# A change to a kernel

A Trainium2 kernel in raw Bass. Each change is traced through the code before it is run; then its result is given, and at the end why.

## The inputs

From the reference program:

~~~python
kernel_name = 'mk_adj_preln_d2_adj_256_a7e1ba'
~~~

The reference program's inputs, by name, type and shape:

~~~text
x: float32 [8, 2048, 256]
adj: int32 [2048, 2048]
L0_gnn_Wq: float32 [256, 256]
L0_gnn_bq: float32 [256]
L0_gnn_Wk: float32 [256, 256]
L0_gnn_bk: float32 [256]
L0_gnn_Wv: float32 [256, 256]
L0_gnn_bv: float32 [256]
L0_gnn_Wo: float32 [256, 256]
L0_gnn_bo: float32 [256]
L0_gnn_gamma: float32 [256]
L0_gnn_beta: float32 [256]
L1_gnn_W: float32 [256, 256]
L1_gnn_a: float32 [128]
~~~

## The kernel

This version passes the check below. Parts that the changes do not touch are left out, as marked.

~~~python
import math
import concourse.bass as bass
from concourse import mybir
from contextlib import ExitStack
ALU = mybir.AluOpType
ACT = mybir.ActivationFunctionType
AX_X = mybir.AxisListType.X
F32 = mybir.dt.float32
F16 = mybir.dt.float16
I32 = mybir.dt.int32
U8 = mybir.dt.uint8
RMAX = bass.bass_isa.ReduceOp.max
P = 128
IW = 512
CHUNK = 256
CLIP = 10.0
EPS = 1e-5
ALPHA = 0.2
BEHIND = 2
LAG = 2
EBUF = 8
# ... lines 22 to 28 stand in the diff
    D = F // 4
    PAIRS = F // (2 * D)
    IB = N // IW
# ... lines 32 to 37 stand in the diff
    G_B = G_QK + G_QK + G_V
    J_B = G_WO + G_TR
    T_IB, T_PR, T_B = NT, IB * NT, PAIRS * IB * NT
    C_IB, C_PR, C_B = NCH, IB * NCH, PAIRS * IB * NCH
    CUT_FIRST, CUT_OTHER = (set(), {1, 3, 5, 7, 9, 11, 13}), {3, 7, 11}
    ADD_FIRST, ADD_OTHER = ({NCH - 1}, {NCH - 1}), set(range(NCH)) - {1, 3, 5}
    assert all(NT - 1 not in s for s in (*CUT_FIRST, CUT_OTHER))
    assert all(NCH - 1 in s for s in (*ADD_FIRST, ADD_OTHER)) and BEHIND <= JC
# ... lines 46 to 54 left out
        before = ib * len(other) + len([t for t in other if t <= upto])
# ... lines 56 to 64 left out
    with ExitStack() as ctx_:
        def sb(name, shape, dt):
            return ctx_.enter_context(nc.sbuf_tensor(name, shape, dt))
        def sem(name):
            return ctx_.enter_context(nc.semaphore(name))
        mask = sb("a_mask", [P, NT, N], U8)
        h = sb("a_h", [P, NT, F], F32)
        xr = sb("a_xr", [P, NT, F], F32)
        o = sb("a_o", [P, NT, F], F32)
        hT = sb("a_hT", [P, KT, N], F32)
        v = sb("a_v", [P, NT, F], F32)
        ctxT = sb("a_ctxT", [P, PAIRS, N], F32)
        q_st = sb("a_q_st", [P, 2, N], F16)
        kh_st = sb("a_kh_st", [P, 2, N], F16)
        kl_st = sb("a_kl_st", [P, 2, N], F16)
        e = sb("a_e", [P, EBUF, 2, IW], F32)
        q_hi, q_lo, k_hi, k_lo = (e[:, EBUF // 2 + i, :, :].rearrange("p a n -> p (a n)").bitcast(F16)
                                  for i in range(4))
        wq, wk = sb("a_wq", [P, KT, F], F32), sb("a_wk", [P, KT, F], F32)
        wv, wo = sb("a_wv", [P, KT, F], F32), sb("a_wo", [P, KT, F], F32)
        bq_c, bk_c = sb("a_bq", [P, PAIRS], F32), sb("a_bk", [P, PAIRS], F32)
        bv_r, bo_r = sb("a_bv", [P, F], F32), sb("a_bo", [P, F], F32)
        gamma_r, beta_r = sb("a_gamma", [P, F], F32), sb("a_beta", [P, F], F32)
        both = sb("a_both", [P, 2, 2, IW], F32)
# ... lines 89 to 93 left out
        part = sb("a_part", [P, IW], F32)
        ident = sb("a_ident", [P, P], F32)
        ones = sb("a_ones", [P, D], F32)
        stats = sb("a_stats", [P, NT, 6], F32)
        mv = sb("a_mv", [P, NT, 2], F32)
        rstd_x, shift_x = sb("a_rstd_x", [P, NT], F32), sb("a_shift_x", [P, NT], F32)
        rstd_r, shift_r = sb("a_rstd_r", [P, NT], F32), sb("a_shift_r", [P, NT], F32)
        rstd_o = sb("a_rstd_o", [P, NT], F32)
        sc = ctx_.enter_context(nc.psum_tensor("a_sc", [P, 4, IW], F32))
        num = ctx_.enter_context(nc.psum_tensor("a_num", [P, 2, IW], F32))
        den = ctx_.enter_context(nc.psum_tensor("a_den", [P, IW], F32))
        pj = ctx_.enter_context(nc.psum_tensor("a_pj", [P, IW], F32))
# ... lines 106 to 111 stand in the diff
        x1_stored = sem("a_x1_stored")
        stats_made = sem("a_stats_made")
        waited = sem("a_waited")
        mv_ready = sem("a_mv_ready")
        pool_step = sem("a_pool_step")
        rstd_ready = sem("a_rstd_ready")
        shift_ready = sem("a_shift_ready")
# ... lines 119 to 141 left out
        ln_ready = sem("a_ln_ready")
        inverse_ready = sem("a_inverse_ready")
        chunk_free = sem("a_chunk_free")
        ctx_added = sem("a_ctx_added")
        ctx_done = sem("a_ctx_done")
        post_step = sem("a_post_step")
        out_ready = sem("a_out_ready")
# ... lines 149 to 154 stand in the diff
            return b * G_B + G_FIRST
        def g_qk_next(b):
            return b * G_B + G_FIRST + G_QK
        def g_v_next(b):
            return b * G_B + G_FIRST + G_QK + G_QK
        def j_wo(b):
            return b * J_B - G_WO
        def j_tr(b, first):
            return 0 if first else b * J_B
        @block.sync
        def _(sp):
            sp.dma_start(h[:], rows_of(x, 0)).then_inc(x_in, 16)
            for w, src in ((wq, wqT), (wk, wkT), (wv, wvT), (wo, woT)):
                sp.dma_start(w[:], src.rearrange("(k p) n -> p k n", p=P)).then_inc(weights_in, 16)
            for c, src in ((bq_c, bq), (bk_c, bk), (bv_c, bv_cols)):
# ... lines 170 to 179 stand in the diff
                    mine = slice(hd * D, (hd + 1) * D)
                    for dst, src in ((kh_st, k_hi), (kl_st, k_lo)):
                        sp.dma_start(dst[0:D, hd, :], src[mine, :]).then_inc(k_stacked, 16)
                        sp.dma_start(dst[D:P, hd, :], src[mine, :]).then_inc(k_stacked, 16)
                for cols, free, done in ((slice(0, IW), IB + 1, q_begun), (slice(IW, N), 2 * IB, q_stacked)):
                    sp.wait_ge(group_free, g + 4 + free)
                    for hd in range(2):
                        mine = slice(hd * D, (hd + 1) * D)
                        sp.dma_start(q_st[0:D, hd, cols], q_hi[mine, cols]).then_inc(done, 16)
                        sp.dma_start(q_st[D:P, hd, cols], q_lo[mine, cols]).then_inc(done, 16)
            def store(b):
                sp.wait_ge(out_ready, b + 1)
                sp.sem_inc(waited, 1)
                sp.dma_start(rows_of(x1, b), o[:]).then_inc(x1_stored, 16)
# ... lines 194 to 216 left out
        def _(pool):
            pool.memset(ident[:], 0.0).then_inc(pool_step, 1)
            pool.memset(ones[:], 1.0).then_inc(const_ready, 1)
# ... lines 220 to 226 left out
            def make_rstd(k, rstd):
                pool.wait_ge(mv_ready, k + 1)
                pool.sem_inc(waited, 1)
                nc.gpsimd.tensor_scalar(rstd[:], mv[:, :, 1], EPS, None, ALU.add).then_inc(pool_step, 1)
                pool.wait_ge(pool_step, k + 3)
                nc.gpsimd.tensor_tensor(rstd[:], rstd[:], half_neg.broadcast_to([P, NT]), ALU.pow).then_inc(rstd_ready, 1)
            def batch(b, first, nxt):
# ... lines 234 to 238 left out
                nc.gpsimd.tensor_tensor(o[:], o[:], spread(bo_r[:], NT), ALU.add).then_inc(bias_added, 1)
                nc.gpsimd.tensor_tensor(xr[:], xr[:], spread(beta_r[:], NT), ALU.add).then_inc(bias_added, 1)
# ... lines 241 to 247 left out
        def _(act):
            nc.scalar.preload_act_table_set("natural_log_exp_and_others")
            act.sem_inc(ln_ready, 1)
            def make_h(t):
                nc.scalar.activation(h[:, t, :], h[:, t, :], ACT.Relu, bias=shift_x[:, t:t + 1],
                                     scale=rstd_x[:, t:t + 1]).then_inc(h_ready, 1)
            def make_o(t):
                nc.scalar.activation(o[:, t, :], xr[:, t, :], ACT.Relu, bias=shift_r[:, t:t + 1],
                                     scale=rstd_r[:, t:t + 1]).then_inc(o_ready, 1)
            def high_halves(first, pr):
                for g in range(G_QK):
                    to, bias = ((k_hi, bk_c), (q_hi, bq_c))[g // IB]
                    act.wait_ge(group_ready, first + g + 1)
                    nc.scalar.activation(to[:, (g % IB) * IW:(g % IB + 1) * IW], sc[:, g % 4, :], ACT.Identity,
                                         bias=bias[:, pr:pr + 1]).then_inc(hi_ready, 1)
            def invert(done):
                act.wait_ge(den_made, done + 3)
                act.wait_ge(ctx_added, done + 1)
                nc.scalar.activation(part[:], den[:], ACT.Ln, bias=lo_sum).then_inc(ln_ready, 1)
                act.wait_ge(ln_ready, done + 2)
                nc.scalar.activation(part[:], part[:], ACT.Exp, scale=-1.0).then_inc(inverse_ready, 1)
# ... lines 269 to 272 left out
            def scale_v_sums(b):
                act.wait_ge(v_sum_ready, b + 1)
                for pr in range(PAIRS):
                    last = nc.scalar.activation(v_sum[:, pr, :], den[:, pr * NCH:(pr + 1) * NCH], ACT.Identity,
                                                bias=bv_lo[:, pr:pr + 1], scale=LO)
                last.then_inc(v_sum_made, 1)
            def attend(b, pr, nxt):
                t0, c0 = b * T_B + pr * T_PR, b * C_B + pr * C_PR
                def block_of(ib, first):
                    for jt in range(NT):
# ... lines 283 to 287 left out
                        nc.scalar.activation(e[:, jt % EBUF, :, :], sc[:, 2 * (jt % 2):2 * (jt % 2) + 2, :],
                                             ACT.Exp, scale=float(D) ** -0.5).then_inc(exp_ready, 1)
# ... lines 290 to 316 left out
                    high_halves(g_qk_next(b), 0)
                    scale_v_sums(b + 1)
            act.wait_ge(shift_ready, 1)
            for t in range(NT):
                make_h(t)
            act.wait_ge(weights_in, 176)
            high_halves(G_TR, 0)
# ... lines 324 to 330 stand in the diff
        @block.vector
        def _(dve):
            dve.sem_inc(group_free, 4)
            dve.sem_inc(chunk_free, 2)
            dve.sem_inc(ctx_added, 1)
            dve.sem_inc(behind_free, 1)
            def stats_of(src, t):
# ... lines 338 to 344 left out
            def make_shift(k):
                dve.wait_ge(rstd_ready, k + 1)
                nc.vector.scalar_tensor_tensor(shift_x[:], mv[:, :, 0], -1.0, rstd_x[:], ALU.mult,
                                               ALU.mult).then_inc(shift_ready, 1)
# ... lines 349 to 351 left out
            def move_hT(first):
                for g in range(G_TR):
                    dve.wait_ge(group_ready, first + g + 1)
                    nc.vector.tensor_copy(hT[:, g % KT, (g // KT) * IW:(g // KT + 1) * IW],
                                          sc[:, g % 4, :]).then_inc(group_free, 1)
            def low_half(first, g, pr, halves):
                hi, lo, bias = ((k_hi, k_lo, bk_c), (q_hi, q_lo, bq_c))[g // IB]
                cols = slice((g % IB) * IW, (g % IB + 1) * IW)
                dve.wait_ge(hi_ready, halves + g + 1)
                nc.vector.scalar_tensor_tensor(lo[:, cols], sc[:, g % 4, :], bias[:, pr:pr + 1],
                                               hi[:, cols], ALU.add, ALU.subtract).then_inc(group_free, 1)
            def move_v(first, g):
                dve.wait_ge(group_ready, first + g + 1)
                nc.vector.tensor_tensor(v[:, 2 * g:2 * g + 2, :], sc[:, g % 4, :].rearrange("p (a f) -> p a f", a=2),
                                        spread(bv_r[:], 2), ALU.add).then_inc(group_free, 1)
# ... lines 367 to 369 left out
            def weigh(b, pr, at, ib, jt):
# ... lines 371 to 377 left out
                nc.vector.scalar_tensor_tensor(slot, slot, HI - LO, spread(mask[:, jt, bass.ds(ib * IW, IW)], 2),
                                               ALU.min, ALU.mult).then_inc(p_ready, 1)
            def add_tiles(at, done, jt):
                dve.wait_ge(p_ready, at + 1)
                dve.wait_ge(den_made, done + 1)
                nc.vector.tensor_tensor(both[:, (jt // JC) % 2, :, :], e[:, (jt - 1) % EBUF, :, :], e[:, jt % EBUF, :, :],
                                        ALU.add).then_inc(both_ready, 1)
            def normalise(done, pr, c, cols, fresh):
                dve.wait_ge(p_used, EBUF + JC * (done + 1))
                dve.wait_ge(inverse_ready, done + 1)
                nc.vector.scalar_tensor_tensor(part[:], num[:, c % 2, :], v_sum[:, pr, c:c + 1],
                                               part[:], ALU.add, ALU.mult).then_inc(chunk_free, 1)
# ... lines 390 to 392 left out
                else:
                    nc.vector.tensor_tensor(cols, cols, part[:], ALU.add).then_inc(ctx_added, 1)
            def add_context(b, g, j):
                dve.wait_ge(behind_ready, j + 1)
                rows = o[:, 2 * g:2 * g + 2, :]
                nc.vector.tensor_tensor(rows, pj[:].rearrange("p (a f) -> p a f", a=2), rows,
                                        ALU.add).then_inc(behind_free, 1)
# ... lines 400 to 403 left out
            def move_hT_group(g, j):
                dve.wait_ge(behind_ready, j + 1)
                nc.vector.tensor_copy(hT[:, g % KT, (g // KT) * IW:(g // KT + 1) * IW], pj[:]).then_inc(behind_free, 1)
            def centre(t):
                nc.vector.scalar_tensor_tensor(o[:, t, :], o[:, t, :], mv[:, t, 0:1], gamma_r[:], ALU.subtract,
                                               ALU.mult).then_inc(post_step, 1)
            def finish(b, t):
                dve.wait_ge(post_step, b * NT + t + 1)
                return nc.vector.scalar_tensor_tensor(o[:, t, :], o[:, t, :], rstd_o[:, t:t + 1], xr[:, t, :],
                                                      ALU.mult, ALU.add)
            def attend(b, pr, first_b, nxt):
                t0, c0 = b * T_B + pr * T_PR, b * C_B + pr * C_PR
                end_last = pr == 0 and not first_b
                def block_of(ib, first, last):
                    for jt in range(NT):
                        if jt % JC == 0 and not (first and jt < LAG * JC):
                            c = jt // JC - LAG
                            cols = ctxT[:, pr, bass.ds((ib if c >= 0 else ib - 1) * IW, IW)]
# ... lines 422 to 459 left out
                for c in range(NCH - LAG, NCH):
                    normalise(c0 + C_PR - NCH + c, pr, c, ctxT[:, pr, N - IW:N], False)
# ... lines 462 to 491 left out
            dve.wait_ge(x_in, 16)
            for t in range(NT):
                stats_of(h, t)
            aggregate(0)
            make_shift(0)
            dve.wait_ge(shift_ready, 1)
            keep()
# ... lines 499 to 504 stand in the diff
                low_half(G_TR, g, 0, 0)
# ... lines 506 to 511 stand in the diff
            with dve.Fori(1, B - 1) as b:
                batch(b, False, True)
            batch(B - 1, False, False)
        @block.tensor
        def _(pe):
            pe.wait_ge(const_ready, 4)
            pe.sem_inc(p_used, EBUF)
# ... lines 519 to 521 left out
            def transpose_h(first, tiles):
                for g in range(G_TR):
                    group(first + g)
                    pe.wait_ge(h_ready, tiles + 4 * (g // KT) + 4)
# ... lines 526 to 530 left out
            def project_qk(first, pr, groups):
                for g in groups:
                    group(first + g)
                    w = (wk, wq)[g // IB]
                    for kt in range(KT):
                        last = nc.tensor.matmul(sc[:, g % 4, :], w[:, kt, pr * P:(pr + 1) * P],
                                                hT[:, kt, (g % IB) * IW:(g % IB + 1) * IW],
                                                start=(kt == 0), stop=(kt == KT - 1))
                    last.then_inc(group_ready, 1)
            def project_v(first):
                for g in range(G_V):
                    group(first + g)
                    for k in range(2):
                        t = 2 * g + k
                        for kt in range(KT):
                            last = nc.tensor.matmul(sc[:, g % 4, k * F:(k + 1) * F], hT[:, kt, t * P:(t + 1) * P],
                                                    wv[:, kt, :], start=(kt == 0), stop=(kt == KT - 1))
                    last.then_inc(group_ready, 1)
            def project_context(g, j):
                pe.wait_ge(behind_free, j + 1)
                for k in range(2):
                    t = 2 * g + k
                    for pr in range(PAIRS):
                        last = nc.tensor.matmul(pj[:, k * F:(k + 1) * F], ctxT[:, pr, t * P:(t + 1) * P],
                                                wo[:, pr, :], start=(pr == 0), stop=(pr == PAIRS - 1))
                last.then_inc(behind_ready, 1)
            def transpose_next(g, j):
                pe.wait_ge(behind_free, j + 1)
                for k in range(4):
                    last = nc.tensor.transpose(pj[:, k * P:(k + 1) * P],
                                               h[:, 4 * (g // KT) + k, (g % KT) * P:(g % KT + 1) * P], ident[:])
                last.then_inc(behind_ready, 1)
            def score(ib, jt):
                rows = slice(jt * P, (jt + 1) * P)
                for hd in range(2):
                    out = sc[:, 2 * (jt % 2) + hd, :]
                    q = q_st[:, hd, bass.ds(ib * IW, IW)]
                    nc.tensor.matmul(out, kh_st[:, hd, rows], q, start=True, stop=False)
                    last = nc.tensor.matmul(out, kl_st[:, hd, rows], q, start=False, stop=True)
                last.then_inc(scores_ready, 1)
            def sum_v(b):
                pe.wait_ge(h_summed, b + 1)
                for pr in range(PAIRS):
                    for kt in range(KT):
                        last = nc.tensor.matmul(den[:, pr * NCH:(pr + 1) * NCH], wv[:, kt, pr * P:(pr + 1) * P],
                                                h_sum[:, kt, :], start=(kt == 0), stop=(kt == KT - 1))
                last.then_inc(v_sum_ready, 1)
            def apply(at, done, jt, pr, inc):
# ... lines 579 to 582 left out
                for hd in range(2):
                    last = nc.tensor.matmul(num[hd * D:(hd + 1) * D, c, :],
                                            v[:, jt, pr * P + hd * D:pr * P + (hd + 1) * D],
# ... lines 586 to 588 left out
            def sum_added(done, c, added):
                pe.wait_ge(both_ready, added)
                pe.wait_ge(ln_ready, done + 1)
                for hd in range(2):
                    last = nc.tensor.matmul(den[hd * D:(hd + 1) * D, :], ones[:], both[:, c % 2, hd, :],
                                            start=True, stop=True)
                last.then_inc(den_made, 1)
            def sum_tiles(at, done, jt):
                pe.wait_ge(p_ready, at + 1)
                pe.wait_ge(ln_ready, done + 1)
                for k in range(JC):
                    for hd in range(2):
                        last = nc.tensor.matmul(den[hd * D:(hd + 1) * D, :], ones[:],
# ... lines 602 to 661 left out
            transpose_h(0, 0)
            pe.wait_ge(weights_in, 176)
            pe.wait_ge(group_free, G_TR + 4)
            project_qk(G_TR, 0, range(G_QK))
            project_v(G_TR + G_QK)
            sum_v(0)
            batch(0, True, True)
# ... lines 669 to 675 stand in the diff
    HW = 2 * IW
    FX = F + 2 * HEADS
    NH = KT * N // HW
    TB = NH * NT
    PB = 4
    TK = IW // P
# ... lines 682 to 687 stand in the diff
    for n in range(NH):
        for k in range(G_END):
            behind[n * NT + 2 + k].append(("end", n - 1, k))
    for i, t in enumerate((31, 32, 33, 37)):
        behind[t] += [("prep", 2 * i), ("prep", 2 * i + 1)]
    for i in range(G_PJ // 2):
        behind[38 + i] += [("prep", G_TR + 2 * i), ("prep", G_TR + 2 * i + 1)]
# ... lines 695 to 697 left out
    with ExitStack() as ctx_:
        def sb(name, shape, dt):
            return ctx_.enter_context(nc.sbuf_tensor(name, shape, dt))
        def sem(name):
            return ctx_.enter_context(nc.semaphore(name))
        mask = sb("b_mask", [P, NT, N], U8)
        hv = sb("b_hv", [P, NT, F], F32)
        u = sb("b_u", [P, NT, F], F32)
        hT = sb("b_hT", [P, KT, N], F32)
        sd = sb("b_sd", [P, NT, 2 * HEADS], F32)
        g32 = sb("b_g32", [P, NT, HEADS, 32], F32)
        r = sb("b_r", [P, HEADS, N], F32)
        p = sb("b_p", [P, PB, 2, HW], F32)
        xr = sb("b_xr", [P, 2, 2 * TK, P], F32)
        num_s = sb("b_num_s", [P, 2, 2, IW], F32)
        den_s = sb("b_den_s", [P, 2, IW], F32)
        y = sb("b_y", [P, 2 * TK, P], F32)
        neg = sb("b_neg", [P, 2 * TK, P], F32)
        wx = sb("b_wx", [P, KT, FX], F32)
# ... lines 717 to 726 stand in the diff
        q, q_next = sb("b_q", [P, HEADS, NT], F32), sb("b_q_next", [P, HEADS, NT], F32)
# ... lines 728 to 734 stand in the diff
        rstd, shift = sb("b_rstd", [P, NT], F32), sb("b_shift", [P, NT], F32)
        num = ctx_.enter_context(nc.psum_tensor("b_num", [P, 2, 2, IW], F32))
# ... lines 737 to 746 stand in the diff
        wx_ready = sem("b_wx_ready")
        x_in = sem("b_x_in")
        xr_in = [sem("b_xr_in0"), sem("b_xr_in1")]
        out_stored = [sem("b_out_stored0"), sem("b_out_stored1")]
        stats_made = sem("b_stats_made")
        waited = sem("b_waited")
        mv_ready = sem("b_mv_ready")
# ... lines 754 to 757 left out
        prep_free = sem("b_prep_free")
# ... lines 759 to 773 left out
        end_free = sem("b_end_free")
# ... lines 775 to 779 left out
        def groups_of(first, nxt):
            return [g for g in order if (nxt or g[0] == "end") and not (first and g[:2] == ("end", -1))]
        def bank_of(first, nxt):
            begin = G_PREP if first else G_PREP + len(groups_of(True, True))
            assert len(groups_of(False, True)) % 2 == 0
            return {g: (begin + i) % 2 for i, g in enumerate(groups_of(first, nxt))}
        def last_banks():
            used = G_PREP + len(groups_of(True, True)) + len(groups_of(False, False))
            return [(used + k) % 2 for k in range(G_END)]
        def batches(eng, batch):
            batch(0, True, True)
# ... lines 791 to 800 stand in the diff
            rows = dram[bass.ds(b, 1), (n % 2) * HW:(n % 2 + 1) * HW, (n // 2) * P:(n // 2 + 1) * P]
            return rows.rearrange("a (t p) f -> p (a t) f", p=P)
        @block.sync
        def _(sp):
# ... lines 805 to 814 stand in the diff
                sp.dma_start(s_dram, s_rows[:]).then_inc(s_out, 16)
                sp.wait_ge(s_out, 16 * b + 16)
                sp.sem_inc(waited, 1)
            def spread_s(b, heads):
                for hd in heads:
                    row = s_dram[hd * NT:(hd + 1) * NT, :].rearrange("(a t) p -> a (t p)", a=1)
                    sp.dma_start(r[:, hd, :], row.broadcast_to([P, N])).then_inc(s_in[hd], 16)
            def load_part(b, n, first):
# ... lines 823 to 825 left out
                sp.dma_start(xr[:, n % 2, :, :], part_of(x1, b, n)).then_inc(xr_in[n % 2], 16)
# ... lines 827 to 830 left out
            def batch(b, first, nxt):
# ... lines 832 to 836 left out
                if nxt:
                    sp.wait_ge(u_ready[1], b + 1)
                    sp.sem_inc(waited, 1)
                    sp.dma_start(hv[:], rows_of(x1, b + 1)).then_inc(x_in, 16)
# ... lines 841 to 863 left out
        def _(pool):
            pool.memset(ident[:], 0.0).then_inc(pool_step, 1)
            pool.memset(half_neg[:], -0.5).then_inc(pool_step, 1)
            pool.memset(ones[:], 1.0).then_inc(const_ready, 1)
# ... lines 868 to 871 left out
            with pool.Fori(0, B) as b:
                pool.wait_ge(mv_ready, b + 1)
                pool.sem_inc(waited, 1)
                nc.gpsimd.tensor_scalar(var_eps[:], mv[:, :, 1], EPS, None, ALU.add).then_inc(pool_step, 1)
# ... lines 876 to 881 left out
        def _(act):
            nc.scalar.preload_act_table_set("natural_log_exp_and_others")
            def make_h(b):
                act.wait_ge(shift_ready, b + 1)
                for t in range(NT):
                    nc.scalar.activation(hv[:, t, :], hv[:, t, :], ACT.Relu, bias=shift[:, t:t + 1],
                                         scale=rstd[:, t:t + 1]).then_inc(h_ready, 1)
            def move_group(b, k, bank):
                act.wait_ge(prep_ready, b * G_PREP + k + 1)
                if k < G_TR:
                    nc.scalar.activation(hT[:, k % KT, (k // KT) * IW:(k // KT + 1) * IW], pj[:, bank, :],
                                         ACT.Copy).then_inc(prep_free, 1)
                elif k < G_TR + G_PJ:
                    nc.scalar.activation(hv[:, k - G_TR, :], pj[:, bank, 0:F], ACT.Copy)
                    nc.scalar.activation(sd[:, k - G_TR, :], pj[:, bank, F:FX], ACT.Copy).then_inc(prep_free, 1)
# ... lines 897 to 903 stand in the diff
                    d = sd[:, :, HEADS + hd]
                    nc.scalar.activation(g[:, hd, :], d, ACT.Exp, bias=top_g[:, hd:hd + 1], scale=ALPHA)
                    last = nc.scalar.activation(q_next[:, hd, :], d, ACT.Exp, bias=top_q[:, hd:hd + 1],
                                                scale=1.0 - ALPHA)
                last.then_inc(gq_ready, 1)
            def make_r(b, heads):
                for hd in heads:
# ... lines 911 to 913 left out
                    nc.scalar.activation(r[:, hd, :], r[:, hd, :], ACT.Exp, scale=ALPHA - 1.0).then_inc(r_ready, 1)
            def copy_sums(b, n):
                act.wait_ge(p_used, PB + (b * NH + n + 1) * NT)
                nc.scalar.activation(den_s[:, n % 2, :], den[:, n % 2, :], ACT.Copy).then_inc(sums_copied, 1)
                nc.scalar.activation(num_s[:, n % 2, :, :], num[:, n % 2, :, :], ACT.Copy).then_inc(sums_copied, 1)
# ... lines 919 to 949 left out
            for k in range(G_PREP):
# ... lines 951 to 957 left out
        def _(dve):
            def stats_of(t):
                nc.vector.bn_stats(stats[:, t, :], hv[:, t, :]).then_inc(stats_made, 1)
# ... lines 961 to 966 left out
            def make_shift(b):
                dve.wait_ge(rstd_ready, b + 1)
                nc.vector.scalar_tensor_tensor(shift[:], mv[:, :, 0], -1.0, rstd[:], ALU.mult,
                                               ALU.mult).then_inc(shift_ready, 1)
            def take_s(b):
                dve.wait_ge(prep_free, b * G_PREP + G_TR + G_PJ)
# ... lines 973 to 975 left out
            def scale_top(b):
                dve.wait_ge(top_ready, b + 1)
                nc.vector.tensor_scalar(top_g[:], top[:], -ALPHA, None, ALU.mult)
                nc.vector.tensor_scalar(top_q[:], top[:], ALPHA - 1.0, None, ALU.mult).then_inc(tops_scaled, 1)
            def make_u(b, hd):
                dve.wait_ge(gq_ready, b + 1)
                cols = slice(hd * D, (hd + 1) * D)
                gain = g[:, hd, :].rearrange("p (t z) -> p t z", z=1)
                nc.vector.tensor_tensor(u[:, :, cols], hv[:, :, cols], gain.broadcast_to([P, NT, D]), ALU.mult)
                last = nc.vector.tensor_copy(g32[:, :, hd, :], gain.broadcast_to([P, NT, 32]))
                if hd % 2:
                    last.then_inc(u_ready[hd // 2], 1)
            def weigh(b, n, jt):
                dve.wait_ge(p_used, b * TB + n * NT + jt + 1)
                cols = slice((n % 2) * HW, (n % 2 + 1) * HW)
                for k in range(2):
                    hd = 2 * (n // 2) + k
                    last = nc.vector.scalar_tensor_tensor(p[:, jt % PB, k, :], r[:, hd, cols], q[:, hd, jt:jt + 1],
                                                          mask[:, jt, cols], ALU.max, ALU.mult)
# ... lines 995 to 1004 stand in the diff
                    nc.vector.tensor_tensor(y[:, ib * TK:(ib + 1) * TK, :].rearrange("p k (a d) -> p k a d", a=2),
# ... lines 1006 to 1011 stand in the diff
                dve.wait_ge(neg_exp, m + 1)
                nc.vector.scalar_tensor_tensor(y[:], y[:], 0.0, neg[:], ALU.max, ALU.add).then_inc(elu_step, 1)
                dve.wait_ge(xr_in[n % 2], 16 * (2 * b + n // 2) + 16)
                dve.wait_ge(elu_step, m + 1)
                part = xr[:, n % 2, :, :]
                nc.vector.scalar_tensor_tensor(part, y[:], -1.0, part, ALU.add, ALU.add).then_inc(out_ready, 1)
            def batch(b, first, nxt):
# ... lines 1019 to 1023 left out
                for n in range(NH):
                    if n % 2 == 0:
                        dve.wait_ge(r_ready, b * HEADS + n + 2)
                    for jt in range(NT):
                        weigh(b, n, jt)
                        i = n * NT + jt
                        if i in (4, 5):
                            make_u(b, i - 2)
                        if jt == 6 and not (first and n == 0):
                            bb, nn = (b, n - 1) if n else (b - 1, 3)
# ... lines 1034 to 1039 stand in the diff
                                    dve.wait_ge(x_in, 16 * b + 32)
                                stats_of(i - 10)
                            if i == 26:
                                aggregate(b + 1)
                            if i == 28:
                                make_shift(b + 1)
                            if i == 49:
                                take_s(b + 1)
# ... lines 1048 to 1058 left out
            for kt in range(KT):
                for part in range(2):
                    if n:
                        dve.wait_ge(wa_step, 2 * n)
                    nc.vector.tensor_tensor(wa[:], wx[:, kt, 0:F].rearrange("p (h d) -> p h d", h=HEADS),
                                            spread(a_r[:, part * D:(part + 1) * D], HEADS), ALU.mult).then_inc(wa_step, 1)
                    dve.wait_ge(wa_step, 2 * n + 1)
                    nc.vector.reduce_sum(wx[:, kt, F + part * HEADS:F + (part + 1) * HEADS], wa[:],
                                         axis=AX_X).then_inc(wa_step, 1)
                    n += 1
            dve.wait_ge(wa_step, 2 * n)
# ... lines 1070 to 1085 stand in the diff
            finish_sums(B - 1, 3, last_banks())
            finish_elu(B - 1, 3)
        @block.tensor
        def _(pe):
            def prepare(b, k, bank):
                if k < G_TR:
                    pe.wait_ge(h_ready, b * NT + 4 * (k // KT) + 4)
                    for i in range(4):
                        t = 4 * (k // KT) + i
                        last = nc.tensor.transpose(pj[:, bank, i * P:(i + 1) * P],
                                                   hv[:, t, (k % KT) * P:(k % KT + 1) * P], ident[:])
                elif k < G_TR + G_PJ:
                    t = k - G_TR
                    if t == 0:
                        pe.wait_ge(prep_free, b * G_PREP + G_TR)
                    for kt in range(KT):
                        last = nc.tensor.matmul(pj[:, bank, 0:FX], hT[:, kt, t * P:(t + 1) * P], wx[:, kt, :],
                                                start=(kt == 0), stop=(kt == KT - 1))
                elif k == ROWS:
                    pe.wait_ge(s_c_ready, b + 1)
                    pe.sem_inc(waited, 1)
                    last = nc.tensor.transpose(pj[0:HEADS * NT, bank, 0:P], s_c[:].rearrange("p h t -> p (h t)"),
# ... lines 1108 to 1114 stand in the diff
                pe.wait_ge(sums_copied, 2 * (b * NH + n) + min(k, 1) + 1)
                src = den_s[:, n % 2, :] if k == 0 else num_s[:, n % 2, k - 1, :]
                for i in range(TK):
                    last = nc.tensor.transpose(pj[:, bank, i * P:(i + 1) * P], src[:, i * P:(i + 1) * P], ident[:])
                last.then_inc(end_ready, 1)
            def released(b, group):
                if group[0] == "prep":
                    return prep_free, (b + 1) * G_PREP + group[1] + 1
                return end_free, (b * NH + group[1]) * G_END + group[2] + 1
            def batch(b, first, nxt):
                groups, at = groups_of(first, nxt), bank_of(first, nxt)
                if first:
                    before = [(prep_free, ROWS + 1), (prep_free, MEAN + 1)]
                else:
                    before = [released(b - 1, g_) for g_ in order[-2:]]
                frees = before + [released(b, g_) for g_ in groups]
                done = 0
# ... lines 1132 to 1156 stand in the diff
                        for ib in range(2):
# ... lines 1158 to 1170 stand in the diff
                                continue
                            pe.wait_ge(*frees[done])
                            done += 1
                            if g_[0] == "prep":
                                prepare(b + 1, g_[1], at[g_])
                            else:
                                bb, nn = (b, g_[1]) if g_[1] >= 0 else (b - 1, 3)
                                finish(bb, nn, g_[2], at[g_])
            pe.wait_ge(const_ready, 3)
            for k in range(G_TR):
                if k >= 2:
# ... lines 1182 to 1188 stand in the diff
                last.then_inc(mask_h_used, 1)
                if t == 0:
                    pe.wait_ge(wx_ready, 1)
                pe.wait_ge(prep_free, G_TR + t - 1)
                prepare(0, G_TR + t, (G_TR + t) % 2)
            for k in (ROWS, MEAN):
# ... lines 1195 to 1200 stand in the diff
                if k == 0:
                    pe.wait_ge(end_free, (B * NH - 1) * G_END)
                if k == 2:
                    pe.wait_ge(end_free, (B * NH - 1) * G_END + 1)
                finish(B - 1, 3, k, last_banks()[k])
def kernel(**inputs):
    import numpy as _np
    import concourse.bacc as _bacc
    from concourse import mybir as _mybir
# ... lines 1210 to 1212 left out
    def put(name, a):
        a = _np.ascontiguousarray(a)
        arrays[name] = a
        return nc.dram_tensor(name, a.shape, _mybir.dt.from_np(a.dtype), kind="ExternalInput").ap()
    x = _np.asarray(inputs["x"])
    B, N, F = x.shape
    f32 = _mybir.dt.float32
    x_d = put("x", x)
    adjT = put("adjT", _np.asarray(inputs["adj"]).T)
    wT = {k: put(f"w{k}T", _np.asarray(inputs[f"L0_gnn_W{k}"]).T) for k in "qkvo"}
    bc = {k: put(f"b{k}_cols", _np.asarray(inputs[f"L0_gnn_b{k}"]).reshape(F // P, P).T) for k in "qkv"}
    br = {k: put(f"b{k}", inputs[f"L0_gnn_b{k}"]) for k in "vo"}
# ... lines 1225 to 1233 stand in the diff
~~~

## The check

Each version is built for the chip and then run in the instruction-level simulator with its race detector on. The run must end, and the outputs must be finite and agree with the reference within bounds. A version can fail by a data race, a semaphore race, a deadlock, NaN or inf, wrong values, a read of memory that it has not written, or a refusal by the build. The simulator fills memory that was never written with NaN and refuses most reads of bytes that still belong to an earlier tile.

## Change 1, to the kernel above

~~~diff
--- before.py
+++ after.py
@@ -22,7 +22,7 @@
 def spread(ap, n):
     p, m = ap.shape
     return ap.rearrange("p (a m) -> p a m", a=1).broadcast_to([p, n, m])
-def layer0(nc, x, adjT, wqT, bq, wkT, bk, wvT, bv, bv_cols, woT, bo, gamma, beta, x1):
+def layer0(nc, x, adjT, wqT, bq, wkT, bk, wvT, bv, bv_cols, woT, bo, gamma, beta, near, x1):
     B, N, F = x.shape
     NT = N // P
     KT = F // P
@@ -32,6 +32,7 @@
     NCH = N // CHUNK
     JC = CHUNK // P
     assert PAIRS == KT == 2 and 2 * D == P and JC == 2 and NT % EBUF == 0
+    NEAR = NT // 2
     LO, HI = math.exp(-CLIP), math.exp(CLIP)
     G_TR, G_V, G_QK, G_WO = KT * NT // 4, NT // 2, 2 * IB, NT // 2
     G_FIRST = G_TR + G_QK + G_V
@@ -106,6 +107,7 @@
         weights_in = sem("a_weights_in")
         adj_in = [sem("a_adj_in0"), sem("a_adj_in1")]
         mask_built = sem("a_mask_built")
+        near_stored = sem("a_near_stored")
         const_ready = sem("a_const_ready")
         x_in = sem("a_x_in")
         xr_in = sem("a_xr_in")
@@ -149,6 +151,8 @@
         block = ctx_.enter_context(nc.Block())
         def stage(t):
             return e[:, 2 * (t % 2):2 * (t % 2) + 2, :, :].rearrange("p a b n -> p (a b n)").bitcast(I32)
+        def near_tile(t):
+            return v[:, (t % NEAR) * 2:(t % NEAR) * 2 + 2, :].rearrange("p a f -> p (a f)").bitcast(U8)[:, 0:N]
         def rows_of(dram, b):
             return dram[bass.ds(b, 1), :, :].rearrange("a (t p) f -> p (a t) f", p=P)
         def g_qk1(b):
@@ -170,10 +174,15 @@
                 sp.dma_start(c[:], src).then_inc(weights_in, 16)
             for r, src in ((bv_r, bv), (bo_r, bo), (gamma_r, gamma), (beta_r, beta)):
                 sp.dma_start(r[:], src.rearrange("(a n) -> a n", a=1).broadcast_to([P, F])).then_inc(weights_in, 16)
+            def store_near(t):
+                sp.wait_ge(mask_built, 2 * (t + 1))
+                sp.dma_start(near[t * P:(t + 1) * P, :], near_tile(t)).then_inc(near_stored, 16)
             for t in range(NT):
                 if t >= 2:
-                    sp.wait_ge(mask_built, t - 1)
+                    store_near(t - 2)
                 sp.dma_start(stage(t), adjT[t * P:(t + 1) * P, :]).then_inc(adj_in[t % 2], 16)
+            store_near(NT - 2)
+            store_near(NT - 1)
             def stack(g):
                 sp.wait_ge(group_free, g + 4 + IB)
                 for hd in range(2):
@@ -324,7 +333,7 @@
             act.wait_ge(const_ready, 4)
             act.wait_ge(bv_scaled, 1)
             scale_v_sums(0)
-            act.wait_ge(mask_built, NT)
+            act.wait_ge(mask_built, 2 * NT)
             with act.Fori(0, B - 1) as b:
                 batch(b, True)
             batch(B - 1, False)
@@ -499,6 +508,9 @@
             for t in range(NT):
                 dve.wait_ge(adj_in[t % 2], 16 * (t // 2 + 1))
                 nc.vector.tensor_scalar(mask[:, t, :], stage(t), 0.0, None, ALU.not_equal).then_inc(mask_built, 1)
+                if t >= NEAR:
+                    dve.wait_ge(near_stored, 16 * (t - NEAR + 1))
+                nc.vector.tensor_scalar(near_tile(t), stage(t), 0.0, None, ALU.is_gt).then_inc(mask_built, 1)
             dve.wait_ge(weights_in, 176)
             move_hT(0)
             for g in range(G_QK):
@@ -506,6 +518,7 @@
             nc.vector.tensor_scalar(bv_lo[:], bv_c[:], CHUNK * LO, None, ALU.mult).then_inc(bv_scaled, 1)
             dve.wait_ge(group_free, G_TR + 4)
             sum_h()
+            dve.wait_ge(near_stored, 16 * NT)
             for g in range(G_V):
                 move_v(G_TR + G_QK, g)
             batch(0, True, True)
@@ -669,7 +682,7 @@
             with pe.Fori(1, B - 1) as b:
                 batch(b, False, True)
             batch(B - 1, False, False)
-def layer1(nc, x1, adjT, w, a, s_dram, out):
+def layer1(nc, x1, near, w, a, s_dram, out):
     B, N, F = x1.shape
     NT, KT, D = N // P, F // P, F // 4
     HEADS = F // D
@@ -682,6 +695,7 @@
     G_TR, G_PJ = KT * NT // 4, NT
     G_PREP = G_TR + G_PJ + 2
     G_END = 3
+    M_IN = 4
     ROWS, MEAN = G_PREP - 2, G_PREP - 1
     assert NH == 4 and KT == 2 and NT == 16
     behind = {t: [] for t in range(TB)}
@@ -717,10 +731,11 @@
         a_r = sb("b_a", [P, 2 * D], F32)
         wa = sb("b_wa", [P, HEADS, D], F32)
         ident = sb("b_ident", [P, P], F32)
-        ones = sb("b_ones", [P, 32], F32)
+        ones = sb("b_ones", [P, P], F32)
         ones_h = sb("b_ones_h", [P, 1], F16)
         lone = sb("b_lone", [1, N], F32)
-        mean_v = sb("b_mean_v", [1, F], F32)
+        lone_c = sb("b_lone_c", [P, NT], F32)
+        mean_v, mean_next = sb("b_mean_v", [P, F], F32), sb("b_mean_next", [P, F], F32)
         s_c = sb("b_s_c", [P, HEADS, NT], F32)
         s_rows = sb("b_s_rows", [HEADS * NT, P], F32)
         g = sb("b_g", [P, HEADS, NT], F32)
@@ -728,7 +743,7 @@
         dmax = sb("b_dmax", [P, HEADS], F32)
         top = sb("b_top", [P, HEADS], F32)
         top_g, top_q = sb("b_top_g", [P, HEADS], F32), sb("b_top_q", [P, HEADS], F32)
-        rz = sb("b_rz", [P, TK, 2, 2], F32)
+        rz, den_c = sb("b_rz", [P, TK, 2, 2], F32), sb("b_den_c", [P, TK, 2, 2], F32)
         stats = sb("b_stats", [P, NT, 6], F32)
         mv = sb("b_mv", [P, NT, 2], F32)
         var_eps, half_neg = sb("b_var", [P, NT], F32), sb("b_half", [P, NT], F32)
@@ -737,10 +752,15 @@
         den = ctx_.enter_context(nc.psum_tensor("b_den", [P, 2, IW], F32))
         pj = ctx_.enter_context(nc.psum_tensor("b_pj", [P, 2, IW], F32))
         weights_in = sem("b_weights_in")
-        adj_in = [sem("b_adj_in0"), sem("b_adj_in1")]
+        mask_in = sem("b_mask_in")
         mask_built = sem("b_mask_built")
         mask_h_used = sem("b_mask_h_used")
         lone_ready = sem("b_lone_ready")
+        lone_turned = sem("b_lone_turned")
+        lone_kept = sem("b_lone_kept")
+        den_ready = sem("b_den_ready")
+        y_step = sem("b_y_step")
+        mean_kept = sem("b_mean_kept")
         const_ready = sem("b_const_ready")
         pool_step = sem("b_pool_step")
         wa_step = sem("b_wa_step")
@@ -791,10 +811,8 @@
             with eng.Fori(1, B - 1) as b:
                 batch(b, False, True)
             batch(B - 1, False, False)
-        def stage(t):
-            return p[:, t % 2, :, :].rearrange("p a n -> p (a n)").bitcast(I32)
         def stage_h(t):
-            return p[:, 2 + t % 2, 0, :].bitcast(F16)
+            return p[:, t % PB, 0, :].bitcast(F16)
         def rows_of(dram, b):
             return dram[bass.ds(b, 1), :, :].rearrange("a (t p) f -> p (a t) f", p=P)
         def part_of(dram, b, n):
@@ -805,10 +823,9 @@
             sp.dma_start(hv[:], rows_of(x1, 0)).then_inc(x_in, 16)
             sp.dma_start(wx[:, :, 0:F], w.rearrange("(k p) n -> p k n", p=P)).then_inc(weights_in, 16)
             sp.dma_start(a_r[:], a.rearrange("(a n) -> a n", a=1).broadcast_to([P, 2 * D])).then_inc(weights_in, 16)
-            for t in range(NT):
-                if t >= 2:
-                    sp.wait_ge(mask_built, 2 * (t - 1))
-                sp.dma_start(stage(t), adjT[t * P:(t + 1) * P, :]).then_inc(adj_in[t % 2], 16)
+            for k in range(M_IN):
+                tiles = slice(k * NT // M_IN, (k + 1) * NT // M_IN)
+                sp.dma_start(mask[:, tiles, :], near.rearrange("(t p) n -> p t n", p=P)[:, tiles, :]).then_inc(mask_in, 16)
             def rows_out(b):
                 sp.wait_ge(prep_free, b * G_PREP + ROWS + 1)
                 sp.sem_inc(waited, 1)
@@ -897,7 +914,7 @@
                 elif k == ROWS:
                     nc.scalar.activation(s_rows[:], pj[0:HEADS * NT, bank, 0:P], ACT.Copy).then_inc(prep_free, 1)
                 else:
-                    nc.scalar.activation(mean_v[:], pj[0:1, bank, 0:F], ACT.Copy, scale=1.0 / N).then_inc(prep_free, 1)
+                    nc.scalar.activation(mean_next[:], pj[:, bank, 0:F], ACT.Copy, scale=1.0 / N).then_inc(prep_free, 1)
             def make_gq(b):
                 act.wait_ge(tops_scaled, b + 1)
                 for hd in range(HEADS):
@@ -995,10 +1012,16 @@
                 last.then_inc(p_ready, 1)
             def finish_sums(b, n, banks):
                 m = b * NH + n
+                if n == 0:
+                    dve.wait_ge(mean_kept, b + 1)
+                alone = lone_c[:, (n % 2) * 2 * TK:(n % 2 + 1) * 2 * TK]
                 dve.wait_ge(end_ready, m * G_END + 1)
-                sums = pj[:, banks[0], :].rearrange("p (k c z) -> p k c z", k=TK, c=4)[:, :, :, 0]
-                nc.vector.reciprocal(rz[:].rearrange("p k a c -> p k (a c)"), sums).then_inc(end_free, 1)
+                sums = pj[:, banks[0], :].rearrange("p (k a i z) -> p k a i z", k=TK, a=2, i=2)[:, :, :, :, 0]
+                nc.vector.tensor_tensor(den_c[:], sums, alone.rearrange("p (z i k) -> p k z i", z=1, i=2)
+                                        .broadcast_to([P, TK, 2, 2]), ALU.add).then_inc(end_free, 1)
                 dve.wait_ge(end_free, m * G_END + 1)
+                nc.vector.reciprocal(rz[:], den_c[:]).then_inc(den_ready, 1)
+                dve.wait_ge(den_ready, m + 1)
                 for ib in range(2):
                     dve.wait_ge(end_ready, m * G_END + 2 + ib)
                     scale = rz[:, :, :, ib].rearrange("p k (a z) -> p k a z", z=1).broadcast_to([P, TK, 2, D])
@@ -1006,6 +1029,11 @@
                                             pj[:, banks[1 + ib], :].rearrange("p (k a d) -> p k a d", k=TK, a=2),
                                             scale, ALU.mult).then_inc(end_free, 1)
                 dve.wait_ge(end_free, (m + 1) * G_END)
+                for t in range(2 * TK):
+                    last = nc.vector.scalar_tensor_tensor(y[:, t, :], mean_v[:, (n // 2) * P:(n // 2 + 1) * P],
+                                                          alone[:, t:t + 1], y[:, t, :], ALU.mult, ALU.add)
+                last.then_inc(y_step, 1)
+                dve.wait_ge(y_step, m + 1)
                 nc.vector.tensor_scalar(neg[:], y[:], 0.0, None, ALU.min).then_inc(neg_ready, 1)
             def finish_elu(b, n):
                 m = b * NH + n
@@ -1034,6 +1062,9 @@
                             finish_sums(bb, nn, [at[("end", n - 1, k)] for k in range(G_END)])
                         if jt == 9 and not (first and n == 0):
                             finish_elu(*((b, n - 1) if n else (b - 1, 3)))
+                        if i == 10:
+                            dve.wait_ge(prep_free, (b + 1) * G_PREP)
+                            nc.vector.tensor_copy(mean_v[:], mean_next[:]).then_inc(mean_kept, 1)
                         if nxt:
                             if 10 <= i < 10 + NT:
                                 if i == 10:
@@ -1070,16 +1101,17 @@
             dve.sem_inc(wx_ready, 1)
             dve.wait_ge(const_ready, 2)
             for t in range(NT):
-                dve.wait_ge(adj_in[t % 2], 16 * (t // 2 + 1))
-                nc.vector.tensor_scalar(mask[:, t, :], stage(t), 0.0, None, ALU.is_gt).then_inc(mask_built, 1)
-                if t >= 2:
-                    dve.wait_ge(mask_h_used, t - 1)
-                nc.vector.tensor_scalar(stage_h(t), stage(t), 0.0, None, ALU.is_gt).then_inc(mask_built, 1)
+                dve.wait_ge(mask_in, 16 * (t * M_IN // NT + 1))
+                if t >= PB:
+                    dve.wait_ge(mask_h_used, t - PB + 1)
+                nc.vector.tensor_copy(stage_h(t), mask[:, t, :]).then_inc(mask_built, 1)
             dve.wait_ge(mask_h_used, NT)
             nc.vector.tensor_scalar(lone[:], num[0:1, :, :, :].rearrange("p a b n -> p (a b n)"), 0.0, None,
                                     ALU.is_equal).then_inc(lone_ready, 1)
             take_s(0)
             scale_top(0)
+            dve.wait_ge(lone_turned, 1)
+            nc.vector.tensor_copy(lone_c[:], num[:, 0, 0, 0:NT]).then_inc(lone_kept, 1)
             make_u(0, 0)
             make_u(0, 1)
             batches(dve, batch)
@@ -1108,7 +1140,7 @@
                                                ident[:])
                 else:
                     for t in range(NT):
-                        last = nc.tensor.matmul(pj[0:1, bank, 0:F], ones[:, 0:1], hv[:, t, :],
+                        last = nc.tensor.matmul(pj[:, bank, 0:F], ones[:], hv[:, t, :],
                                                 start=(t == 0), stop=(t == NT - 1))
                 last.then_inc(prep_ready, 1)
             def finish(b, n, k, bank):
@@ -1132,25 +1164,10 @@
                 for n in range(NH):
                     s, pr = n % 2, n // 2
                     m = b * NH + n
-                    rows = (n % 2) * HW
                     if not (first and n < 2):
                         pe.wait_ge(sums_copied, 2 * (m - 1))
                     if n % 2 == 0:
-                        if n == 0:
-                            pe.wait_ge(prep_free, (b + 1) * G_PREP)
                         pe.wait_ge(u_ready[pr], b + 1)
-                    for ib in range(2):
-                        alone = lone[0:1, rows + ib * IW:rows + (ib + 1) * IW]
-                        for k in range(2):
-                            nc.tensor.matmul(num[k * D:(k + 1) * D, s, ib, :],
-                                             mean_v[0:1, pr * P + k * D:pr * P + (k + 1) * D], alone,
-                                             start=True, stop=False)
-                    for ib in range(2):
-                        alone = lone[0:1, rows + ib * IW:rows + (ib + 1) * IW]
-                        for k in range(2):
-                            c = 2 * k + ib
-                            nc.tensor.matmul(den[c * 32:(c + 1) * 32, s, :], ones[0:1, :], alone,
-                                             start=True, stop=False)
                     for jt in range(NT):
                         end = jt == NT - 1
                         pe.wait_ge(p_ready, b * TB + n * NT + jt + 1)
@@ -1158,13 +1175,13 @@
                             for k in range(2):
                                 nc.tensor.matmul(num[k * D:(k + 1) * D, s, ib, :],
                                                  u[:, jt, pr * P + k * D:pr * P + (k + 1) * D],
-                                                 p[:, jt % PB, k, ib * IW:(ib + 1) * IW], start=False, stop=end)
+                                                 p[:, jt % PB, k, ib * IW:(ib + 1) * IW], start=(jt == 0), stop=end)
                         for ib in range(2):
                             for k in range(2):
                                 c = 2 * k + ib
                                 last = nc.tensor.matmul(den[c * 32:(c + 1) * 32, s, :], g32[:, jt, 2 * pr + k, :],
                                                         p[:, jt % PB, k, ib * IW:(ib + 1) * IW],
-                                                        start=False, stop=end)
+                                                        start=(jt == 0), stop=end)
                         last.then_inc(p_used, 1)
                         for g_ in behind[n * NT + jt]:
                             if g_ not in at:
@@ -1182,7 +1199,7 @@
                     pe.wait_ge(prep_free, k - 1)
                 prepare(0, k, k % 2)
             for t in range(NT):
-                pe.wait_ge(mask_built, 2 * t + 2)
+                pe.wait_ge(mask_built, t + 1)
                 for k in range(N // IW):
                     last = nc.tensor.matmul(num[0:1, k // 2, k % 2, :], ones_h[:], stage_h(t)[:, k * IW:(k + 1) * IW],
                                             start=(t == 0), stop=(t == NT - 1))
@@ -1195,6 +1212,11 @@
                 pe.wait_ge(prep_free, k - 1)
                 prepare(0, k, k % 2)
             pe.wait_ge(lone_ready, 1)
+            for t in range(NT):
+                last = nc.tensor.matmul(num[:, 0, 0, t:t + 1], lone[0:1, t * P:(t + 1) * P], ones[0:1, 0:1],
+                                        start=True, stop=True)
+            last.then_inc(lone_turned, 1)
+            pe.wait_ge(lone_kept, 1)
             pe.sem_inc(p_used, PB)
             batches(pe, batch)
             for k in range(G_END):
@@ -1225,9 +1247,10 @@
     gamma, beta = put("gamma", inputs["L0_gnn_gamma"]), put("beta", inputs["L0_gnn_beta"])
     w1, a1 = put("w1", inputs["L1_gnn_W"]), put("a1", inputs["L1_gnn_a"])
     x1 = nc.dram_tensor("x1", (B, N, F), f32, kind="Internal").ap()
+    near = nc.dram_tensor("near", (N, N), _mybir.dt.uint8, kind="Internal").ap()
     s_rows = nc.dram_tensor("s_rows", (4 * N // P, P), f32, kind="Internal").ap()
     out = nc.dram_tensor("out", (B, N, F), f32, kind="ExternalOutput").ap()
-    layer0(nc, x_d, adjT, wT["q"], bc["q"], wT["k"], bc["k"], wT["v"], br["v"], bc["v"], wT["o"], br["o"], gamma, beta, x1)
-    layer1(nc, x1, adjT, w1, a1, s_rows, out)
+    layer0(nc, x_d, adjT, wT["q"], bc["q"], wT["k"], bc["k"], wT["v"], br["v"], bc["v"], wT["o"], br["o"], gamma, beta, near, x1)
+    layer1(nc, x1, near, w1, a1, s_rows, out)
     r = _run(nc, [arrays], core_ids=[0])
     return r.results[0]["out"]
~~~

### Trace

1. The hunks, in order.
- `layer0` gains a `near` argument, `NEAR = NT // 2` and the semaphore `near_stored`.
- `near_tile(t)` views a piece of `v` as U8.
- The SP load loop calls `store_near(t - 2)` in place of the old `mask_built` wait, with two more stores after the loop.
- ACT's wait on `mask_built` becomes `2 * NT`.
- DVE adds an `is_gt` write per tile, a partial wait on `near_stored`, and a full wait ahead of `move_v`.
- `layer1` takes `near` in place of `adjT`. `M_IN = 4` loads fill `mask` on `mask_in`. `ones` widens to [P, P].
- `lone_c`, `mean_next` and `den_c` are new, and `mean_v` becomes [P, F].
- `stage_h` uses all four `p` slots.
- `finish_sums` adds the lone terms on DVE. PE drops the lone seed matmuls, starts its groups at `jt == 0`, and turns `lone` into columns of `num`.
- The host adds an internal DRAM tensor `near`.

2. Shapes of `near_tile`. The assertions printed for `layer1` give NT = 16 and KT = 2, so N = 2048, F = 256 and NEAR = 8. `v[:, (t % NEAR) * 2:(t % NEAR) * 2 + 2, :]` is 2 x 256 x 4 = 2048 bytes, exactly N U8 elements. Tiles 0 to 7 use rows 0 to 15 of `v`; tile 8 returns to rows 0 and 1. In bounds.

3. Is `stage(t)` safe in `layer0`? SP at t = 2 runs `store_near(0)`, which waits for `mask_built` 2, meaning both DVE reads of `stage(0)`, and then loads `stage(2)`. At t = 15 it waits for 28, both reads of tile 13. The last two stores wait for 30 and 32. No staging slot is overwritten early.

4. Does a store read bytes that DVE has finished? `store_near(t)` waits for `2 * (t + 1)`, which includes the `is_gt` increment of tile t. Both increments per tile come from DVE in order, so the count is unambiguous.

5. Now the reuse of `v` by tile 8. DVE executes `dve.wait_ge(near_stored, 16 * (t - NEAR + 1))`, which is 16 at t = 8, then overwrites the bytes that store 0 reads. Which increments can make the 16? Every `store_near` increments the single semaphore `near_stored`, and SP nowhere waits on it. Before DVE reaches this wait it has finished tiles 0 to 7, so `mask_built` has reached 16 (17 after the `not_equal` of tile 8). SP can therefore have issued stores 0 through 7, so up to eight DMAs may be in flight on that semaphore.

6. Does anything else order store 0 before it? DVE has also waited on `adj_in[0]` for load 8, issued after stores 0 to 6. The Trainium skill's DMA page says completion is not FIFO per issuing engine, and that two DMAs in flight sharing one semaphore let a wait for 16 pass on a later DMA's engine completions while the earlier one is unfinished. So load 8's arrival proves nothing about store 0. At t = 8 the wait for 16 can be met by a mix of increments from stores 0 to 7. At t = 12 the wait is 80, with stores 0 to 11 possible. At t = 15 it is 128, with stores 0 to 14 possible. Each of these partial waits is ambiguous, and behind it lies a possible overwrite of bytes a store still reads.

7. The full wait `dve.wait_ge(near_stored, 16 * NT)` before `move_v` needs all 256 increments, so it is unambiguous and protects `v` afterwards. The old loads avoid the problem with `adj_in[t % 2]`, one semaphore per slot, where the reload waits on DVE; `near_stored` has no such split.

8. `mask_in` in `layer1`. Four loads are issued back to back, each `.then_inc(mask_in, 16)`, with no wait between. DVE waits `16 * (t * M_IN // NT + 1)`: 16 for t = 0 to 3, 32 for 4 to 7, 48 for 8 to 11, 64 for 12 to 15. With four loads in flight, the 16 can come from any of them, so `tensor_copy(stage_h(t), mask[:, t, :])` may read a part still landing. Only the 64 is a sound total. This is the same defect a second time.

9. `stage_h`. `p[:, t % PB, 0, :]` is 1024 F32, or 2048 F16, matching a mask tile. At t = 4 DVE waits for `mask_h_used` 1, so PE has consumed slot 0; at t = 15 it waits for 12, freeing slot 3. PE waits `t + 1`, one increment per tile now. These counts agree.

10. The turn of `lone`. PE waits `lone_ready`, so DVE has finished reading `num[0:1]`. Each matmul has K = 1, M = 128 and one column; each `start=True` clears bits but not data, so the sixteen columns survive. DVE copies after `lone_turned`, and PE waits for `lone_kept` before releasing `p_used`. The first `weigh` waits on that `p_used`, so the later DVE reads of `lone_c` are ordered.

11. The removed seeds. PE dropped `prep_free, (b + 1) * G_PREP`, and DVE takes that wait at i = 10 before copying `mean_next`. Does it hang? Batch b's preparation is issued before batch b starts, so no later DVE step is needed. `finish_sums` with n = 0 runs at i = 22, after `mean_kept` reaches b + 1. For n = 3 of the prior batch it runs at i = 6, before `mean_v` changes. Correct order.

12. The denominators. `sums` runs over k, a, i with c = 2a + i, matching `c = 2 * k + ib`. `alone` maps tile i * 4 + k to the same axes. Only `sums` is in PSUM, so the operand rule is met. `den_ready`, `end_free` and `y_step` separate the dependent DVE operations. A lone column gives 0 + 1, so no zero divide. SBUF growth is under 2 KiB.

13. DRAM `near` is written whole before the final `near_stored` wait. How the two layers are separated lies at the end of blocks, with nothing printed that contradicts it.

14. Weighing. The values and shapes trace cleanly. Two sets of waits are not closed: the partial ones on `near_stored`, met first, and those on `mask_in`. Both accept increments from different concurrent DMAs, whatever the schedule's actual timing. The underlying overlap of data is possible but follows from the ambiguous wait, so a semaphore race ranks ahead of a data race. The forecast is that the version fails by a semaphore race on `near_stored`.

Verdict before the run: it fails with a semaphore race (chance of passing: 9 in 100).

### Result

The version failed with a semaphore race.

~~~text
SemaphoreRace: DVE (I-11376) waits for semaphore $147 b_mask_in >= 16, which can be met by SP (I-10588) (incremented it to 16) and also by SP (I-10591) (incremented it to 64): on hardware the wait may pass after either.
~~~

## Trying a fix

Step 8 found it: the message's I-10588 (to 16) and I-10591 (to 64) fit its first and fourth loads. Each load needs its own semaphore, which keeps the four-part overlap. Step 5's `near_stored` is not named; chaining its stores removes the same ambiguity there.

~~~diff
--- before.py
+++ after.py
@@ -176,4 +176,6 @@
                 sp.dma_start(r[:], src.rearrange("(a n) -> a n", a=1).broadcast_to([P, F])).then_inc(weights_in, 16)
             def store_near(t):
+                if t:
+                    sp.wait_ge(near_stored, 16 * t)
                 sp.wait_ge(mask_built, 2 * (t + 1))
                 sp.dma_start(near[t * P:(t + 1) * P, :], near_tile(t)).then_inc(near_stored, 16)
@@ -753,5 +755,5 @@
         pj = ctx_.enter_context(nc.psum_tensor("b_pj", [P, 2, IW], F32))
         weights_in = sem("b_weights_in")
-        mask_in = sem("b_mask_in")
+        mask_in = [sem(f"b_mask_in{k}") for k in range(M_IN)]
         mask_built = sem("b_mask_built")
         mask_h_used = sem("b_mask_h_used")
@@ -826,5 +828,5 @@
             for k in range(M_IN):
                 tiles = slice(k * NT // M_IN, (k + 1) * NT // M_IN)
-                sp.dma_start(mask[:, tiles, :], near.rearrange("(t p) n -> p t n", p=P)[:, tiles, :]).then_inc(mask_in, 16)
+                sp.dma_start(mask[:, tiles, :], near.rearrange("(t p) n -> p t n", p=P)[:, tiles, :]).then_inc(mask_in[k], 16)
             def rows_out(b):
                 sp.wait_ge(prep_free, b * G_PREP + ROWS + 1)
@@ -1102,5 +1104,5 @@
             dve.wait_ge(const_ready, 2)
             for t in range(NT):
-                dve.wait_ge(mask_in, 16 * (t * M_IN // NT + 1))
+                dve.wait_ge(mask_in[t * M_IN // NT], 16)
                 if t >= PB:
                     dve.wait_ge(mask_h_used, t - PB + 1)
~~~

Each `mask_in[k]` receives exactly one load's 16, so DVE's wait names that load, and the loop passes all four before `weigh`. Store t is issued only after stores 0 to t - 1 have landed, so later increments follow the counted ones; no cycle arises, since those stores wait on nothing later. Three more semaphores should fit. The remaining risk is a second fault in the lone or mean handling that the first message hid. Chance of passing: 82 in 100.

The patched version passed the check.

The run reports no race with both parts of the patch in; the patched version was not run on a chip. The patch cures the `mask_in` fault and keeps four separate loads. The `near_stored` hunk was not tested alone, and the ambiguity that the try names there was already closed by DVE's waits on `adj_in`, as the hindsight shows. That hunk orders more than the fault needs: each store, and the staging loads that SP issues behind it, waits until all earlier stores have landed.

## Why change 1 failed

The deciding rule is in the Trainium skill's DMA page: a DMA's engines finish independently, and when two DMAs in flight share a semaphore, a later one's completions can fill a wait meant for the earlier. A chip could be harmed too: `tensor_copy(stage_h(t), mask[:, t, :])` could read rows still landing, and that page reports such stale reads measured on trn2. Before the change, `adj_in[t % 2]` gave each slot its own semaphore, with each reload held behind `mask_built`.

The trace in hindsight. The forecast had the right class of failure, but its final step blamed the wrong semaphore. Step 8 holds the reported cause, with the waits 16, 32, 48 and 64 correctly counted.

Step 14 is false in "fails by a semaphore race on `near_stored`": the message names `b_mask_in`.

Step 6 is false in "load 8's arrival proves nothing about store 0". By the Trainium skill's DMA page, these stores and loads over 128 partitions on SP's queue all run on the same 16 engines, and an engine's semaphore write lands only after that engine's earlier writes. Load 8 was issued after stores 0 to 6, so its full count shows that those stores have landed. In the same way load t covers stores 0 to t - 2.

Step 5's "up to eight DMAs may be in flight" is therefore false too, since only store 7 can be, and the overwrite that step 6 fears cannot occur. Step 14 is also wrong to count the `near_stored` waits as not closed. The partial waits on `mask_in` have no such earlier wait in front of them: a later load's increments from one engine can stand in for an earlier load's from another.

Step 13 rests on left-out lines about the layers' boundary.

To carry over. When a change issues several DMAs back to back on one semaphore, check every wait for less than the full total of those in flight. It shows which data has landed only when each increment that it does not count comes after the wait or after the increments that it counts; otherwise something else, such as another wait, must already have shown that the data landed. One semaphore per DMA in flight, or a wait for all of them, is enough.
